# A change to a kernel

A Trainium2 kernel in raw Bass. Each change is traced through the code before it is run; then its result is given, and at the end why.

## The inputs

The reference program's inputs, by name, type and shape:

~~~text
x: float32 [50000, 128]
src: int32 [12500]
dst: int32 [12500]
edge_attr_128: float32 [12500, 128]
edge_attr_20: float32 [12500, 20]
edge_weight: float32 [12500]
L0_gnn_bn_weight: float32 [128]
L0_gnn_bn_bias: float32 [128]
L0_gnn_bn_mean: float32 [128]
L0_gnn_bn_var: float32 [128]
L0_gnn_t: float32 []
L0_gnn_W1: float32 [128, 256]
L0_gnn_b1: float32 [256]
L0_gnn_ln_weight: float32 [256]
L0_gnn_ln_bias: float32 [256]
L0_gnn_W2: float32 [256, 128]
L0_gnn_b2: float32 [128]
L1_gnn_w1: float32 [128, 128]
L1_gnn_b1: float32 [128]
L1_gnn_w2: float32 [128, 128]
L1_gnn_b2: float32 [128]
L1_gnn_gamma: float32 [128]
L1_gnn_beta: float32 [128]
L2_gnn_W_in2f: float32 [128, 128]
L2_gnn_W_f1: float32 [20, 128]
L2_gnn_b_f1: float32 [128]
L2_gnn_W_f2: float32 [128, 128]
L2_gnn_b_f2: float32 [128]
L2_gnn_W_o1: float32 [128, 128]
L2_gnn_b_o1: float32 [128]
L2_gnn_W_o2: float32 [128, 128]
L2_gnn_b_o2: float32 [128]
L3_gnn_W1l: float32 [128, 128]
L3_gnn_b1l: float32 [128]
L3_gnn_W1r: float32 [128, 128]
L3_gnn_W2l: float32 [128, 128]
L3_gnn_b2l: float32 [128]
L3_gnn_W2r: float32 [128, 128]
~~~

## The kernel

This version passes the check below. Parts that the changes do not touch are left out, as marked.

~~~python
import concourse.bass as bass
import numpy as np
from concourse import mybir
from contextlib import ExitStack
F32, BF16, I32 = mybir.dt.float32, mybir.dt.bfloat16, mybir.dt.int32
ALU, ACT, AX = mybir.AluOpType, mybir.ActivationFunctionType, mybir.AxisListType
N, E, D, RBF = 50000, 12500, 128, 20
P, R = 125, 4
G = P * R
NG, EG = N // G, E // G
SPLIT = 112
U = 4
EPS = 1e-5
NOWHERE = 100000
# ... lines 15 to 25 stand in the diff
    def __init__(self, k, c):
        self.k, self.c = k, c
        self.slot = c % U
# ... lines 29 to 36 left out
def wait(eng, sem, at, per=1, late=0, base=0):
# ... lines 38 to 64 left out
    def __init__(self, nc):
        self.nc, self.taken = nc, []
    def sem(self, name):
        self.taken.append(self.nc.alloc_semaphore(name=name))
        return self.taken[-1]
# ... lines 70 to 75 left out
def sem_list(K, name, n=U):
    return [K.sem(f"{name}{i}") for i in range(n)]
def setup(nc, K, I):
    def keep(name, shape, dt=F32):
        return K.ctx.enter_context(nc.sbuf_tensor(name, shape, dt))
    def sem(name):
        return K.sem(name)
    K.ident = keep("ident", [128, 128])
    K.eps, K.one, K.tiny = keep("eps", [128, 1]), keep("one", [128, 1]), keep("tiny", [128, 1])
    K.bn_sum, K.fold, K.bs, K.bo = keep("bn_sum", [128, 2]), keep("fold", [128, 8]), keep("bs", [128, 1]), keep("bo", [128, 1])
    K.last = keep("last", [P, EG, R])
    K.spc, K.alone = keep("spc", [128, 128]), keep("alone", [128, 128])
    K.ones3 = keep("ones3", [128, 128], BF16)
    K.ones_all = K.ones3
    K.col = {n: i for i, n in enumerate(COLS)}
    K.cols = keep("cols", [128, len(COLS)])
    K.mats = keep("mats", [128, 1920])
    K.W1c, K.W2 = K.mats[:, 0:256], K.mats[:, 256:512].rearrange("p (h n) -> p h n", h=2)
    K.wi = {n: i for i, n in enumerate(WEIGHTS)}
    K.bo2_rows = K.mats[:, 1792:1920]
    K.wf1 = keep("wf1", [RBF, 128])
    K.bias, K.bias_y, K.bias_o = keep("bias", [128, 640], BF16), keep("bias_y", [128, 512], BF16), keep("bias_o", [128, 512], BF16)
# ... lines 98 to 103 stand in the diff
                                                         ("from_", "first_", "of_h3", "to_s", "to_d", "d_slot")]
    K.c = lambda n: K.cols[:, K.col[n]:K.col[n] + 1]
    K.W = lambda n: K.mats[:, 512 + 128 * K.wi[n]:640 + 128 * K.wi[n]]
    with ExitStack() as ctx:
        def tmp(name, shape, dt=F32):
            return ctx.enter_context(nc.sbuf_tensor(name, shape, dt))
        rows_ = tmp("brows", [128, 640])
        part = [tmp(f"bpart{i}", [128, 640], BF16) for i in range(3)]
        rest = [tmp(f"brest{i}", [128, 640]) for i in range(2)]
# ... lines 113 to 115 left out
        consts, made, sq, split, wide, slots = sem("consts"), sem("made"), sem("sq"), sem("split"), sem("wide"), sem("slots")
# ... lines 117 to 156 left out
                def link(ins):
                    chain[0] += 1
                    ins.then_inc(made, 1)
                    dve.wait_ge(made, chain[0])
# ... lines 161 to 210 left out
def gather_rows(nc, pool, data, table, idx, sem, before=lambda g: None):
# ... lines 212 to 216 left out
def steps(n, stages):
    lag = max(s[0] for s in stages)
    for i in range(n + lag):
        for late, stage in stages:
            if 0 <= i - late < n:
                stage(i - late)
def past(eng, sem, t, per=1):
    if t >= 0:
        eng.wait_ge(sem, (t + 1) * per)
def past_slot(eng, sems, t, per):
    if t >= 0:
        eng.wait_ge(sems[t % len(sems)], (t // len(sems) + 1) * per)
# ... lines 229 to 240 left out
def gen_all(nc, K, out):
    ctx = ExitStack()
    def sb(n, shape, dt=F32, k=2):
        return [ctx.enter_context(nc.sbuf_tensor(f"g_{n}{i}", shape, dt)) for i in range(k)]
    def sem(n):
        return K.sem(f"g_{n}")
# ... lines 247 to 258 left out
    with ctx:
        X = sb("x", [128, G], k=NX)
        HT, SQ, Z, ZT = sb("hT", [128, G]), sb("sq", [P, R, 256]), sb("z", [P, R, 256]), sb("zT", [128, 2, G])
# ... lines 262 to 277 left out
        xsT, hn, xdT, xdc, m2, ms, lg, mx0, mx, c1, d1, d2, ex, me, den, num, lden, inv, ag, ha, same, pens = [sem(n) for n in (
            "xsT", "hn", "xdT", "xdc", "m2", "ms", "lg", "mx0", "mx", "c1", "d1", "d2", "ex", "me", "den", "num", "lden", "inv",
            "ag", "ha", "same", "pens")]
        noded, map_init, map_set, map_got = [sem(n) for n in ("noded", "map_init", "map_set", "map_got")]
        with nc.Block() as block:
# ... lines 283 to 412 left out
                def log(q):
                    past(act, red, q)
                    past(act, rs, q - 2)
                    nc.scalar.activation(LS[q % 2][:, :], SS[q % 2][:, :], ACT.Ln, bias=K.eps[0:P, :], scale=1.0 / 256).then_inc(ls, 1)
# ... lines 417 to 466 left out
            def _(dve):
# ... lines 468 to 500 left out
                def positive(q, g):
                    i = g % 2
                    past(dve, m2, g)
                    nc.vector.tensor_scalar(MS[i][:, :], MS[i][:, :], 0.0, 1e-7, ALU.max, ALU.add).then_inc(ms, 1)
# ... lines 505 to 546 left out
                def join(q, g):
# ... lines 548 to 552 left out
                nc.vector.memset(K.same[:, E:E + 1], 0.0)
                walk(seq, [(-5, "edge", maximum), (1, "all", reduce), (-4, "edge", fall), (4, "all", reduce_o), (-1, "edge", share),
# ... lines 555 to 560 stand in the diff
        seq.append(("node", t))
        if t >= 7 and t % 4 == 3:
# ... lines 563 to 567 left out
    ctx = ExitStack()
    with ctx:
        def sb(n, shape, dt=F32, k=2):
            return [ctx.enter_context(nc.sbuf_tensor(f"gin_{n}{i}", shape, dt)) for i in range(k)]
        def sem(n):
            return K.sem(f"gin_{n}")
        X, HR = sb("x", [P, 2 * R, D], k=4), sb("hr", [P, 2 * R, D], k=3)
        XE, HE, XS = sb("xe", [P, R, D]), sb("he", [P, R, D]), sb("xs", [P, R, D], k=4)
        XT, UT, SUM = sb("xT", [128, G]), sb("uT", [128, G]), sb("sum", [128, G])
# ... lines 577 to 579 left out
        now, before = sb("now", [EG, G], I32, k=1)[0], sb("before", [EG, G], I32, k=1)[0]
        place, start, run, zeros = [sb(n, [EG, G], k=1)[0] for n in ("place", "start", "run", "zeros")]
        ends, tops = sb("ends", [1, EG + 1], k=1)[0], sb("tops", [1, EG + 1], k=1)[0]
        pX, pU, pR, pS = K.ps[0:2], K.ps[2:4], K.ps[4:7], K.ps[7]
        xin, ein, got, kept, stored, stored_e = [sem_list(K, f"gin_{n}", k) for n, k in (
# ... lines 585 to 590 stand in the diff
        def out_of(q):
            kind, t = seq[q]
            return HR[t // 2 % 3][:, t % 2 * R:t % 2 * R + R, :] if kind == "node" else HE[t % 2][:, :, :]
        with nc.Block() as block:
# ... lines 595 to 617 left out
                def keep(q):
                    kind, g = seq[q]
                    if kind == "dst":
                        past_slot(sp, got, g, 16 * R)
                        move(sp, slots_of(K.xs1, g), flat(XS[g % 4]), kept[g % 4])
# ... lines 623 to 650 left out
            def _(pe):
                def turn_s(q):
                    kind, g = seq[q]
                    if kind == "dst":
# ... lines 655 to 660 stand in the diff
                def turn_x(q):
# ... lines 662 to 670 left out
                def first(q):
# ... lines 672 to 675 left out
                    row = t if kind == "node" else 0
                    other = mask[:, :] if kind == "node" else K.same[:, G * t + 1:G * t + G + 1]
                    nc.tensor.matmul(pU[q % 2][:, 0:G], neg[:, row:row + 1].to_broadcast([128, 128]), other, start=False, stop=True).then_inc(u, 1)
                def back(q):
                    past(pe, ut, q)
                    past(pe, hr, q - 3)
                    past(pe, sq, q - 3)
                    for j in range(R):
                        m = nc.tensor.matmul(pR[q % 3][0:P, D * j:D * j + D], UT[q % 2][:, P * j:P * j + P], K.W("w2"), start=True, stop=True)
                    m.then_inc(hp, 1)
                def turn_count(n):
                    if n == 0:
                        past(pe, made, 4)
                        nc.tensor.transpose(pS[0:1, 0:EG], start[:, G - 1:G], K.ident[0:EG, 0:EG]).then_inc(turned, 1)
                    else:
                        past(pe, made, 6)
                        nc.tensor.transpose(pS[0:EG, 256:257], tops[0:1, 0:EG], K.ident[0:1, 0:1]).then_inc(turned, 1)
                past(pe, masked, 2)
# ... lines 694 to 699 stand in the diff
                        turn_s(i + 1)
# ... lines 701 to 713 left out
                def square(q):
                    past(act, hp, q)
                    past(act, acc, q - 2)
                    nc.scalar.activation(QR[q % 2][:, :], pR[q % 3][0:P, :], ACT.Square).then_inc(sq, 1)
# ... lines 718 to 728 left out
            def _(dve):
# ... lines 730 to 751 left out
                def link(ins):
                    chain[0] += 1
                    ins.then_inc(made, 1)
                    dve.wait_ge(made, chain[0])
# ... lines 756 to 781 left out
                                        N - 0.5, None, ALU.is_gt).then_inc(masked, 1)
# ... lines 783 to 788 stand in the diff
                        sums(i + 1)
# ... lines 790 to 800 left out
class Fold:
    def __init__(self, nc, K, pm, pa):
        self.nc, self.K, self.pm, self.pa = nc, K, pm, pa
        self.made, self.sq, self.e, self.ln, self.pc, self.hm = [K.sem(f"bn_{n}") for n in ("made", "sq", "e", "ln", "pc", "hm")]
        self.c = [K.fold[:, i:i + 1] for i in range(8)]
    def on_vector(self, dve):
        nc, K, c, n = self.nc, self.K, self.c, 1.0 / N
        chain = [0]
        def link(ins):
            chain[0] += 1
            ins.then_inc(self.made, 1)
            dve.wait_ge(self.made, chain[0])
# ... lines 813 to 823 left out
        link(nc.vector.tensor_scalar(c[5], K.c("bo1"), 0.0, LOG2, ALU.max, ALU.subtract))
# ... lines 825 to 829 left out
    def on_scalar(self, act):
        nc, K, c = self.nc, self.K, self.c
# ... lines 832 to 839 left out
        nc.scalar.activation(c[6], c[7], ACT.Ln, bias=K.one[:, :]).then_inc(self.ln, 1)
    def on_tensor(self, pe):
        nc, K = self.nc, self.K
# ... lines 843 to 849 stand in the diff
        self.sq_rows = ctx.enter_context(nc.sbuf_tensor(f"{name}_sq", [P, R, width], F32))
        self.s, self.l, self.r = [[ctx.enter_context(nc.sbuf_tensor(f"{name}_{n}{i}", [P, R], F32)) for i in range(2)] for n in "slr"]
        self.squared, self.summed, self.logged, self.root = [K.sem(f"{name}_{n}") for n in ("squared", "summed", "logged", "root")]
    def square(self, act, k, rows_, ready):
        past(act, ready, k)
        past(act, self.summed, k - 1)
        self.nc.scalar.activation(self.sq_rows[:, :, :].rearrange("p r d -> p (r d)"), rows_, ACT.Square).then_inc(self.squared, 1)
# ... lines 857 to 860 left out
    def reduce_of(self, dve):
        return lambda k: self.reduce(dve, k)
    def log_of(self, act):
        return lambda k: self.log(act, k)
    def log(self, act, k):
        past(act, self.summed, k)
        past(act, self.root, k - 2)
        self.nc.scalar.activation(self.l[k % 2][:, :], self.s[k % 2][:, :], ACT.Ln, bias=self.K.eps[0:P, :],
                                  scale=1.0 / self.width).then_inc(self.logged, 1)
    def exp(self, act, k, used):
        past(act, self.logged, k)
        past(act, used, k - 2)
        self.nc.scalar.activation(self.r[k % 2][:, :], self.l[k % 2][:, :], ACT.Exp, scale=-0.5).then_inc(self.root, 1)
    def times(self, k):
        return spread_cols(self.r[k % 2][:, :], self.width)
def flat(tile):
    return tile[:, :, :].rearrange("p r d -> p (r d)")
def slots_of(table, k, base=0):
    return table[base + G * k:base + G * k + G, :].rearrange("(p r) d -> p (r d)", p=P)
def banked(bank):
    return bank[0:P, :].rearrange("p (r d) -> p r d", r=R)
class Pairs:
    def __init__(self, nc, K, name, ctx):
        self.nc, self.K = nc, K
        self.sq_rows = ctx.enter_context(nc.sbuf_tensor(f"{name}_sq", [P, 2 * R, D], F32))
        self.s, self.l, self.r = [[ctx.enter_context(nc.sbuf_tensor(f"{name}_{n}{i}", [P, 2 * R], F32)) for i in range(2)] for n in "slr"]
        self.squared, self.summed, self.logged, self.root = [K.sem(f"{name}_{n}") for n in ("squared", "summed", "logged", "root")]
    def square(self, act, k, rows_, ready, per):
        past(act, ready, k, per)
        past(act, self.summed, k - 1)
        self.nc.scalar.activation(flat(self.sq_rows), rows_, ACT.Square).then_inc(self.squared, 1)
# ... lines 892 to 895 left out
    def log(self, act, k):
        past(act, self.summed, k)
        past(act, self.root, k - 2)
        self.nc.scalar.activation(self.l[k % 2][:, :], self.s[k % 2][:, :], ACT.Ln, bias=self.K.eps[0:P, :],
                                  scale=1.0 / D).then_inc(self.logged, 1)
    def exp(self, act, k, used):
        past(act, self.logged, k)
        past(act, used, k - 2)
        self.nc.scalar.activation(self.r[k % 2][:, :], self.l[k % 2][:, :], ACT.Exp, scale=-0.5).then_inc(self.root, 1)
    def times(self, k):
        return self.r[k % 2][:, :].rearrange("p (r o) -> p r o", o=1).to_broadcast([P, 2 * R, D])
# ... lines 907 to 910 left out
class Nodes:
    def __init__(self, nc, K, out, name, ctx, first, count, banks, outs=3):
        def sb(n, shape, dt=F32, k=2):
            return [ctx.enter_context(nc.sbuf_tensor(f"{name}_{n}{i}", shape, dt)) for i in range(k)]
        def sem(n):
            return K.sem(f"{name}_{n}")
        self.nc, self.K, self.table, self.begin, self.count = nc, K, out, first, count
        self.pH, self.pA, self.pX, self.pU, self.pC = banks
        self.outs = outs
        self.X, self.H, self.OUT = [sb(n, [P, 2 * R, D], k=k) for n, k in (("x", 3), ("h", 3), ("out", outs))]
        self.A, self.B = sb("a", [P, 2 * R, D]), sb("b", [P, 2 * R, D])
        self.BT, self.XT, self.HT = sb("bT", [128, G]), sb("x3T", [128, G]), sb("h3T", [128, G])
        self.na, self.nb, self.nc_ = [Pairs(nc, K, f"{name}_{n}", ctx) for n in ("na", "nb", "nc")]
        self.xin, self.stored = sem_list(K, f"{name}_xin", 3), sem_list(K, f"{name}_stored", outs)
        (self.hT, self.bt, self.back, self.a, self.x2, self.b, self.x3, self.x3T, self.xt, self.u, self.ht, self.cs, self.done) = [
            sem(n) for n in ("hT", "bt", "back", "a", "x2", "b", "x3", "x3T", "xt", "u", "ht", "cs", "done")]
        self.freed = self.done
# ... lines 928 to 966 left out
    def hidden(self, pe, k, h):
        if k < self.count:
            t = 2 * k + h
            past(pe, self.xt, t)
            past(pe, self.ht, t - 1)
            self.nc.tensor.matmul(self.pU[:, 0:G], self.K.W("W1rT"), self.XT[h][:, :], start=True, stop=True).then_inc(self.u, 1)
# ... lines 973 to 986 stand in the diff
            t = 2 * k + h
            past(act, self.hT, t)
            past(act, self.back, t - 2)
            self.nc.scalar.activation(self.BT[h][:, :], self.pH[:, 0:G], ACT.Relu, bias=self.K.bo[:, :], scale=self.K.bs[:, :]).then_inc(self.bt, 1)
    def copy_x3(self, act, k, h):
        if k < self.count:
# ... lines 993 to 1005 stand in the diff
    def log_a(self, act, k):
# ... lines 1007 to 1067 left out
    def __init__(self, nc, K, out, name, ctx, first, count, banks):
        super().__init__(nc, K, out, name, ctx, first, count, banks, 2)
        self.WAS = [ctx.enter_context(nc.sbuf_tensor(f"{name}_was{i}", [P, 2 * R, D], F32)) for i in range(1)]
        self.SET = [ctx.enter_context(nc.sbuf_tensor(f"{name}_set{i}", [P, 2 * R], I32)) for i in range(2)]
        self.win, self.isset, self.freed = sem_list(K, f"{name}_win", 1), K.sem(f"{name}_isset"), K.sem(f"{name}_freed")
# ... lines 1073 to 1105 left out
    ctx = ExitStack()
# ... lines 1107 to 1138 left out
def edges_first(nc, K, CR, rounds):
    name, last = "ef", EG - 1
    ctx = ExitStack()
    with ctx:
        def sb(n, shape, dt=F32, k=2):
            return [ctx.enter_context(nc.sbuf_tensor(f"{name}_{n}{i}", shape, dt)) for i in range(k)]
        def sem(n):
            return K.sem(f"{name}_{n}")
        X, H, HS_ = sb("x", [P, R, D], k=3), sb("h", [P, R, D], k=3), sb("hs", [P, R, D], k=4)
        F, EW, SR = sb("f", [RBF, G], k=3), sb("ew", [128, G], k=4), sb("sr", [P, G], I32, k=4)
        BT, XT, AB, SP, WT, SUM, MT = [sb(n, [128, G]) for n in ("bT", "x2T", "ab", "sp", "wT", "sum", "mT")]
        A, X2, MR, SEL = sb("a", [P, R, D]), sb("x2", [P, R, D], k=3), sb("mr", [P, R, D]), sb("sel", [P, R, G])
        RM = sb("rm", [P, R])
        SC, CNT, DL = [sb(n, [P, EG, R], k=1)[0] for n in ("sc", "cnt", "dl")]
# ... lines 1153 to 1155 left out
        na = Scaled(nc, K, f"{name}_na", ctx)
        pT, pB, pX, pH, pG, pW, pM, pC = K.ps
# ... lines 1158 to 1166 stand in the diff
            def _(pool):
# ... lines 1168 to 1204 left out
                def keep(k):
                    past(sp, x2, k)
                    move(sp, slots_of(K.x2d, last - k), flat(X2[k % 3]), kept[k % 3])
# ... lines 1208 to 1224 left out
            def _(pe):
# ... lines 1226 to 1243 left out
                def project(k):
                    past(pe, xt, k)
                    past(pe, scan, k - 1)
                    nc.tensor.matmul(pH[:, 0:G], K.W("in2f"), XT[k % 2][:, :], start=True, stop=True).then_inc(hp, 1)
# ... lines 1248 to 1254 stand in the diff
                    past(pe, wt, k - 1)
                    nc.tensor.matmul(pW[:, 0:G], K.W("f2"), SP[k % 2][:, :], start=True, stop=True).then_inc(wp, 1)
# ... lines 1257 to 1276 left out
            def _(act):
# ... lines 1278 to 1287 left out
                def size(k):
                    past(act, g1, k)
                    past(act, sp_, k - 2)
                    nc.scalar.activation(AB[k % 2][:, :], pG[:, 0:G], ACT.Abs, bias=K.c("bf1")).then_inc(ab, 1)
                def expo(k):
                    past(act, ab, k)
                    nc.scalar.activation(AB[k % 2][:, :], AB[k % 2][:, :], ACT.Exp, scale=-1.0).then_inc(e1, 1)
# ... lines 1295 to 1304 stand in the diff
                    nc.scalar.activation(flat(MR[k % 2]), pM[0:P, :], ACT.Copy).then_inc(mr, 1)
                def keep_c(k):
                    past(act, cp, k)
# ... lines 1308 to 1314 stand in the diff
                def residual(k):
                    past(dve, back, k)
# ... lines 1317 to 1329 left out
                def sums(k):
                    past(dve, hp, k)
                    past(dve, scan, k - 1)
                    past(dve, mt, k - 2)
                    c = G * (last - k)
# ... lines 1335 to 1349 stand in the diff
                    past(dve, wt, k)
                    past(dve, mT, k - 2)
                    nc.vector.tensor_tensor(MT[k % 2][:, :], WT[k % 2][:, :], SUM[k % 2][:, :], ALU.mult).then_inc(mt, 1)
# ... lines 1353 to 1409 left out
    def keep(sp, m):
        past_slot(sp, got, m, 16 * R)
        move(sp, slots_of(K.ys, m), CR[:, m % 6, :], kept[m % 6])
# ... lines 1413 to 1423 left out
    def __init__(self, K, CR, IV):
        def at(lo, n):
            return [CR[:, lo + i, :].rearrange("p (r d) -> p r d", r=R) for i in range(n)]
        self.K, self.IV = K, IV
        self.X, self.H, self.Y, self.XD, self.YD = at(6, 3), at(9, 3), at(12, 3), at(15, 3), at(18, 4)
        self.xin, self.din, self.got = K.lasting("em_xin", 3), K.lasting("em_din", 3), K.lasting("em_got", 4)
# ... lines 1430 to 1440 left out
def edges_middle(nc, K, out, ins):
    name = "em"
    ctx = ExitStack()
    with ctx:
        def sb(n, shape, dt=F32, k=2):
            return [ctx.enter_context(nc.sbuf_tensor(f"{name}_{n}{i}", shape, dt)) for i in range(k)]
        def sem(n):
            return K.sem(f"{name}_{n}")
# ... lines 1449 to 1451 left out
        BT, YT, YTD = sb("bT", [128, G]), sb("yT", [128, G]), sb("ydT", [128, G])
        A, B, BD, C = sb("a", [P, R, D]), sb("b", [P, R, D], k=3), sb("bd", [P, R, D], k=3), sb("c", [P, R, D], k=4)
        AB, SP, ABD, SPD = sb("ab", [128, G]), sb("sp", [128, G]), sb("abd", [128, G]), sb("spd", [128, G])
        XT, XTD, HT, HTD = sb("x3T", [128, G]), sb("x3dT", [128, G]), sb("hT", [128, G]), sb("hdT", [128, G])
        SUM, ME = sb("sum", [128, G]), sb("me", [128, G])
        HR, HRD = sb("hr", [P, R, D]), sb("hrd", [P, R, D])
        na, nb, nbd, nc_ = [Scaled(nc, K, f"{name}_{n}", ctx) for n in ("na", "nb", "nbd", "nc")]
# ... lines 1459 to 1469 stand in the diff
                def get(k):
# ... lines 1471 to 1515 left out
            def _(pe):
# ... lines 1517 to 1533 left out
                def turn_back(k):
                    past(pe, bt, k)
                    past(pe, a, k - 1)
                    for j in range(R):
                        m = nc.tensor.matmul(pB[0:P, D * j:D * j + D], BT[k % 2][:, P * j:P * j + P], K.cm[:, :], start=True, stop=True)
# ... lines 1539 to 1551 stand in the diff
                    past(pe, bd, k - 1)
                    nc.tensor.matmul(pO[0:P, :], K.ones3[:, 0:P], K.bias_u[:, :], start=True, stop=False)
                    for j in range(R):
                        m = nc.tensor.matmul(pO[0:P, D * j:D * j + D], SP[k % 2][:, P * j:P * j + P], K.W("o2"), start=False, stop=j == R - 1)
# ... lines 1556 to 1561 left out
                        m = nc.tensor.matmul(pO[0:P, D * j:D * j + D], SPD[k % 2][:, P * j:P * j + P], K.W("o2"), start=False, stop=j == R - 1)
# ... lines 1563 to 1578 left out
                    nc.tensor.matmul(pU[:, 0:G], K.W("W1rT"), XT[k % 2][:, :], start=True, stop=True).then_inc(u, 1)
# ... lines 1580 to 1583 left out
                    nc.tensor.matmul(pU[:, 0:G], K.W("W1rT"), XTD[k % 2][:, :], start=True, stop=False)
                    nc.tensor.matmul(pU[:, 0:G], K.W("W1lT"), ME[k % 2][:, :], start=False, stop=True).then_inc(ud, 1)
# ... lines 1586 to 1591 left out
                def back_hd(k):
                    past(pe, htd, k)
                    past(pe, hr, k)
                    for j in range(R):
                        m = nc.tensor.transpose(pH[0:P, D * j:D * j + D], HTD[k % 2][:, P * j:P * j + P], K.ident[:, :])
# ... lines 1597 to 1604 stand in the diff
                steps(EG, [(0, turn), (0, turn_y), (0, turn_back), (1, turn_x3), (0, first), (0, turn_yd), (1, hidden), (1, turn_x3d),
                           (0, first_d), (1, back_h), (1, second), (0, update), (1, hidden_d), (0, update_d), (1, back_hd)])
            @block.scalar
            def _(act):
                def relu_b(k):
# ... lines 1610 to 1627 left out
                def log(k):
                    past(act, e1, k)
                    nc.scalar.activation(AB[k % 2][:, :], AB[k % 2][:, :], ACT.Ln, bias=K.one[:, :]).then_inc(l1, 1)
# ... lines 1631 to 1634 left out
                def expo_d(k):
                    past(act, abd, k)
                    nc.scalar.activation(ABD[k % 2][:, :], ABD[k % 2][:, :], ACT.Exp, scale=-1.0).then_inc(e1d, 1)
                def log_d(k):
                    past(act, e1d, k)
# ... lines 1640 to 1648 stand in the diff
                    nc.scalar.activation(XTD[k % 2][:, :], pX[:, 0:G], ACT.Copy).then_inc(xdt, 1)
                def relu_h(k):
# ... lines 1651 to 1662 stand in the diff
                    nc.scalar.activation(flat(HR[k % 2]), pH[0:P, :], ACT.Copy).then_inc(hr, 1)
                nc.scalar.preload_act_table_set("natural_log_exp_and_others")
                steps(EG, [(0, relu_b), (1, lambda k: nbd.square(act, k, flat(BD[k % 3]), bd)), (2, lambda k: nc_.exp(act, k, done)), (0, copy_y),
# ... lines 1666 to 1672 stand in the diff
            def _(dve):
                def residual(k):
# ... lines 1675 to 1678 left out
                                                   op0=ALU.mult, op1=ALU.add).then_inc(a, 1)
# ... lines 1680 to 1708 stand in the diff
                    nc.vector.tensor_tensor(B[k % 3][:, :, :], B[k % 3][:, :, :], nb.times(k), ALU.mult).then_inc(x3, 1)
# ... lines 1710 to 1715 left out
                def apply_bd(k):
# ... lines 1717 to 1724 left out
                def average(k):
# ... lines 1726 to 1728 left out
                    nc.vector.tensor_tensor(ME[k % 2][:, :], SUM[k % 2][:, :], IV[k % 3][:, :], ALU.mult).then_inc(me, 1)
                def rows_hd(k):
# ... lines 1731 to 1746 stand in the diff
    ctx = ExitStack()
    with ctx:
        def sb(n, shape, dt=F32, k=2):
            return [ctx.enter_context(nc.sbuf_tensor(f"{name}_{n}{i}", shape, dt)) for i in range(k)]
        def sem(n):
            return K.sem(f"{name}_{n}")
        n = LateNodes(nc, K, out, "lt", ctx, NG // 2 - LATE, LATE, (K.ps[0], K.ps[1:3], K.ps[3:5], K.ps[5], K.pairs[3]))
        NH = EG - 1
        H, XD = sb("h", [P, R, D], k=NH), sb("xd", [P, R, D], k=3)
        HT, SUM, ME, IV, HTD = sb("hT", [128, G]), sb("sum", [128, G]), sb("me", [128, G]), sb("iv", [128, G], k=3), sb("hdT", [128, G], k=3)
        C = sb("c", [P, R, D], k=3)
        norm = Scaled(nc, K, f"{name}_n", ctx)
        pT, pC = K.ps[1:3], K.ps[3:5]
        got, din, sent = sem_list(K, "el_got", NH), sem_list(K, "el_din", 3), sem_list(K, "el_sent", 3)
        hT, ht, scan, me, cs, c, done = [sem(n) for n in ("hT", "ht", "scan", "me", "cs", "c", "done")]
# ... lines 1762 to 1813 left out
                        nc.tensor.matmul(pC[k % 2][0:P, D * j:D * j + D], HTD[k % 3][:, P * j:P * j + P], K.W("W2rT"), start=False, stop=False)
# ... lines 1815 to 1856 left out
    K = Kit(nc)
    K.I = I
    K.ctx = ExitStack()
    with K.ctx:
        K.pairs = [K.ctx.enter_context(nc.psum_tensor(f"banks{i}", [128, 1024], F32)) for i in range(4)]
        K.ps = [K.pairs[i // 2][:, 512 * (i % 2):512 * (i % 2) + 512] for i in range(8)]
        K.M = nc.dram_tensor("row_of", [N, 1], I32).ap()
        K.acc = nc.dram_tensor("acc", [N + G, D], F32).ap()
        K.x1 = nc.dram_tensor("x1", [N + E, D], F32).ap()
        K.h = nc.dram_tensor("h", [N + E, D], F32).ap()
        K.xs1, K.hs, K.x2d, K.ys, K.x3d = [nc.dram_tensor(n, [E, D], F32).ap() for n in
            ("x1_of_src", "h_of_src", "x2_of_dst", "y_of_src", "x3_of_dst")]
        K.h3 = nc.dram_tensor("h3", [2 * E, D], F32).ap()
        K.h3dT = nc.dram_tensor("h3_of_dst_T", [EG * 128, G], F32).ap()
        K.inv = nc.dram_tensor("inverse_count", [EG, G], F32).ap()
        setup(nc, K, I)
        K.end_phase()
        def sem(n):
            return K.sem(n)
# ... lines 1876 to 1885 left out
        ins = Inputs(K, CR, IV)
        side, keep, kept_all, ahead = sums_and_gather(K, CR, ROUNDS, sem("added"), sem_list(K, "y_got", 6), sem_list(K, "y_kept", 6), ins)
# ... lines 1888 to 1934 left out
~~~

## The check

Each version is built for the chip and then run in the instruction-level simulator with its race detector on. The run must end, and the outputs must be finite and agree with the reference within bounds. A version can fail by a data race, a semaphore race, a deadlock, NaN or inf, wrong values, a read of memory that it has not written, or a refusal by the build. The simulator fills memory that was never written with NaN and refuses most reads of bytes that still belong to an earlier tile.

## Change 1, to the kernel above

~~~diff
--- before.py
+++ after.py
@@ -15,11 +15,12 @@
 CH = G
 LATE = 10
 UNSET = 1e30
+LOG2 = float(np.log(2.0))
 VECS = [("bn_weight", "L0_gnn_bn_weight"), ("bn_bias", "L0_gnn_bn_bias"), ("bn_mean", "L0_gnn_bn_mean"),
         ("bn_var", "L0_gnn_bn_var"), ("g0", None), ("g1", None), ("c0", None), ("c1", None),
         ("L1_b1", "L1_gnn_b1"), ("L1_b2", "L1_gnn_b2"), ("gamma", "L1_gnn_gamma"),
         ("beta", "L1_gnn_beta"), ("bf1", "L2_gnn_b_f1"), ("bf2", "L2_gnn_b_f2"), ("bo1", "L2_gnn_b_o1"),
-        ("b1l", "L3_gnn_b1l"), ("t", None)]
+        ("b1l", "L3_gnn_b1l"), ("b2l", "L3_gnn_b2l"), ("t", None)]
 COLS = [n for n, _ in VECS] + ["s0", "o0", "tmp"]
 WEIGHTS = ["w1", "w2", "in2f", "f2", "o1", "o2", "W1lT", "W1rT", "W2lT", "W2rT"]
 class At:
@@ -98,6 +99,7 @@
     K.bias_s, K.bias_u = keep("bias_s", [128, 512], BF16), keep("bias_u", [128, 512], BF16)
     K.twice, K.cm = keep("twice", [128, 128]), keep("cm", [128, 128])
     K.same = keep("same", [128, E + 1], BF16)
+    K.b2c, K.b1s, K.b1d, K.bf2s, K.nbo1, K.nbf1 = [keep(n, [128, 1]) for n in ("b2c", "b1s", "b1d", "bf2s", "nbo1", "nbf1")]
     idx = keep("idx", [P, 3, EG, R], I32)
     K.src, K.dst, nxt = idx[:, 0], idx[:, 1], idx[:, 2]
     K.from_, K.first, K.of_h3, K.to_s, K.to_d, K.slot = [keep(n, [P, EG, R], I32) for n in
@@ -555,6 +557,56 @@
                            (-2, "edge", weighted), (1, "all", lambda q: scale(q, 0)), (1, "all", lambda q: scale(q, 1)), (-7, "edge", message),
                            (-1, "edge", join), (4, "all", apply), (-7, "edge", positive), (-8, "edge", runs_of), (-5, "edge", falls),
                            (-4, "edge", sums)])
+class Prepared:
+    def __init__(self, nc, K, bank, ctx):
+        self.nc, self.K, self.bank = nc, K, bank
+        self.made, self.told = K.sem("pr_made"), K.sem("pr_told")
+        self.count = 0
+        self.wide, self.row, self.rest = [ctx.enter_context(nc.sbuf_tensor(f"pr_{n}", [128, 128], F32)) for n in ("wide", "row", "rest")]
+        self.part = [ctx.enter_context(nc.sbuf_tensor(f"pr_part{i}", [128, 128], BF16)) for i in range(3)]
+    def link(self, dve, ins):
+        self.count += 1
+        ins.then_inc(self.made, 1)
+        dve.wait_ge(self.made, self.count)
+    def on_tensor(self, pe, n):
+        nc, K, bank = self.nc, self.K, self.bank
+        if n == 0:
+            pe.wait_ge(self.made, 3)
+            nc.tensor.matmul(bank[:, 320:448], self.wide[:, :], K.W("o2"), start=True, stop=True)
+            nc.tensor.matmul(bank[:, 304:305], K.W("f2"), self.rest[:, 0:1], start=True, stop=True)
+            nc.tensor.matmul(bank[:, 301:302], K.cm[:, :], K.c("b2l"), start=True, stop=True).then_inc(self.told, 1)
+        else:
+            pe.wait_ge(self.made, 4)
+            nc.tensor.matmul(bank[:, 302:303], K.W("W1rT"), K.b2c[:, :], start=True, stop=True)
+            nc.tensor.matmul(bank[:, 303:304], K.W("W1lT"), K.b2c[:, :], start=True, stop=True).then_inc(self.told, 1)
+    def on_vector(self, dve, n):
+        nc, K, bank = self.nc, self.K, self.bank
+        if n == 0:
+            self.link(dve, nc.vector.tensor_scalar(self.rest[:, 0:1], K.c("bf1"), LOG2, None, ALU.subtract))
+            self.link(dve, nc.vector.tensor_scalar(self.rest[:, 1:2], K.c("bo1"), LOG2, None, ALU.subtract))
+            self.link(dve, nc.vector.tensor_scalar(self.wide[:, :], K.ident[:, :], 0.0, self.rest[:, 1:2], ALU.mult, ALU.add))
+        elif n == 1:
+            dve.wait_ge(self.told, 1)
+            self.link(dve, nc.vector.tensor_copy(K.b2c[:, :], bank[:, 301:302]))
+            self.link(dve, nc.vector.tensor_tensor(K.bf2s[:, :], bank[:, 304:305], K.c("bf2"), ALU.add))
+            self.link(dve, nc.vector.tensor_tensor(self.row[:, :], bank[:, 320:448], K.bo2_rows[:, :], ALU.add))
+            self.link(dve, nc.vector.tensor_scalar(K.nbo1[:, :], K.c("bo1"), -1.0, None, ALU.mult))
+            self.link(dve, nc.vector.tensor_scalar(K.nbf1[:, :], K.c("bf1"), -1.0, None, ALU.mult))
+        else:
+            dve.wait_ge(self.told, 2)
+            self.link(dve, nc.vector.tensor_tensor(K.b1s[:, :], K.c("b1l"), bank[:, 302:303], ALU.subtract))
+            self.link(dve, nc.vector.tensor_tensor(K.b1d[:, :], K.c("b1l"), bank[:, 303:304], ALU.subtract))
+            self.link(dve, nc.vector.tensor_copy(self.part[0][:, :], self.row[:, :]))
+            self.link(dve, nc.vector.tensor_tensor(self.rest[:, :], self.row[:, :], self.part[0][:, :], ALU.subtract))
+            self.link(dve, nc.vector.tensor_copy(self.part[1][:, :], self.rest[:, :]))
+            self.link(dve, nc.vector.tensor_tensor(self.row[:, :], self.rest[:, :], self.part[1][:, :], ALU.subtract))
+            self.link(dve, nc.vector.tensor_copy(self.part[2][:, :], self.row[:, :]))
+            wide = K.bias_u[:, :].rearrange("p (r d) -> p r d", r=R)
+            part = [p[:, :].rearrange("p (o d) -> p o d", o=1).to_broadcast([128, R, D]) for p in self.part]
+            self.link(dve, nc.vector.tensor_scalar(wide, part[0], K.ident[:, 0:1], None, ALU.mult))
+            for i in (1, 2):
+                self.link(dve, nc.vector.scalar_tensor_tensor(out=wide, in0=part[i], scalar=K.ident[:, i:i + 1], in1=wide,
+                                                              op0=ALU.mult, op1=ALU.add))
 def gin(nc, K):
     seq = []
     for t in range(NG):
@@ -585,6 +637,7 @@
             ("xin", 4), ("ein", 2), ("got", 4), ("kept", 4), ("stored", 3), ("stored_e", 2))]
         xT, xs, sT, scan, u, ut, sq, acc, zeroed, hp, hr, masked, small_in, placed, made, turned, inv, totals = [sem(n) for n in (
             "xT", "xs", "sT", "scan", "u", "ut", "sq", "acc", "zeroed", "hp", "hr", "masked", "small_in", "placed", "made", "turned", "inv", "totals")]
+        pr = Prepared(nc, K, pS, ctx)
         def rows_of(q):
             kind, t = seq[q]
             return X[t // 2 % 4][:, t % 2 * R:t % 2 * R + R, :] if kind == "node" else XE[t % 2][:, :, :]
@@ -655,6 +708,7 @@
                         past_slot(pe, got, g, 16 * R)
                         past(pe, scan, g - 1)
                         past(pe, made, 7)
+                        pe.wait_ge(pr.made, 18)
                         for j in range(R):
                             m = nc.tensor.transpose(pS[:, P * j:P * j + P], XS[g % 4][:, j, :], K.ident[0:P, 0:P])
                         m.then_inc(sT, 1)
@@ -694,6 +748,8 @@
                 for i in range(NQ + 2):
                     if i in (3, 5):
                         turn_count(i // 4)
+                    if i in (2, 4):
+                        pr.on_tensor(pe, i // 4)
                     if i < NQ:
                         turn_x(i)
                     if i + 1 < NQ:
@@ -783,6 +839,8 @@
                 for i in range(NQ + 2):
                     if i in (1, 4, 6):
                         count(i // 3)
+                    if i in (0, 3, 5):
+                        pr.on_vector(dve, (i + 1) // 3)
                     if i < NQ:
                         copy(i)
                     if i + 1 < NQ:
@@ -843,7 +901,6 @@
         nc.tensor.matmul(self.pm[:, 0:1], K.W("w2"), K.bn_sum[:, 0:1], start=True, stop=True).then_inc(self.hm, 1)
         pe.wait_ge(self.made, 12)
         nc.tensor.matmul(self.pa[:, 0:128], K.spc[:, :], K.W("o2"), start=True, stop=True).then_inc(self.pc, 1)
-LOG2 = float(np.log(2.0))
 class Scaled:
     def __init__(self, nc, K, name, ctx, width=D):
         self.nc, self.K, self.width = nc, K, width
@@ -973,14 +1030,15 @@
     def second(self, pe, k, h):
         if k < self.count:
             t, K = 2 * k + h, self.K
-            past(pe, self.ht, t)
+            past(pe, self.xt, t)
             past(pe, self.freed, k - 1)
             bank = self.pC[0:P, 512 * h:512 * h + 512]
-            self.nc.tensor.matmul(bank, K.ones3[:, 0:P], K.bias_s[:, :], start=True, stop=False)
             for j in range(R):
-                o = bank[:, D * j:D * j + D]
-                self.nc.tensor.matmul(o, self.XT[h][:, P * j:P * j + P], K.ident[:, :], start=False, stop=False)
-                m = self.nc.tensor.matmul(o, self.HT[h][:, P * j:P * j + P], K.W("W2rT"), start=False, stop=j == R - 1)
+                self.nc.tensor.matmul(bank[:, D * j:D * j + D], self.XT[h][:, P * j:P * j + P], K.ident[:, :], start=j == 0, stop=False,
+                                      is_transpose=True)
+            past(pe, self.ht, t)
+            for j in range(R):
+                m = self.nc.tensor.matmul(bank[:, D * j:D * j + D], self.HT[h][:, P * j:P * j + P], K.W("W2rT"), start=False, stop=j == R - 1)
             m.then_inc(self.cs, 1)
     def relu_b(self, act, k, h):
         if k < self.count:
@@ -993,13 +1051,13 @@
             t, bank = 2 * k + h, self.pX[h % len(self.pX)]
             past(act, self.x3T, t)
             past(act, self.cs, t - 2)
-            self.nc.scalar.activation(self.XT[h][:, :], bank[:, 0:G], ACT.Copy).then_inc(self.xt, 1)
+            self.nc.scalar.activation(self.XT[h][:, :], bank[:, 0:G], ACT.Identity, bias=self.K.b2c[:, :]).then_inc(self.xt, 1)
     def relu_h(self, act, k, h):
         if k < self.count:
             t = 2 * k + h
             past(act, self.u, t)
             past(act, self.cs, t - 2)
-            self.nc.scalar.activation(self.HT[h][:, :], self.pU[:, 0:G], ACT.Relu, bias=self.K.c("b1l")).then_inc(self.ht, 1)
+            self.nc.scalar.activation(self.HT[h][:, :], self.pU[:, 0:G], ACT.Relu, bias=self.K.b1s[:, :]).then_inc(self.ht, 1)
     def square_a(self, act, k):
         if k < self.count:
             self.na.square(act, k, flat(self.A[k % 2]), self.a, 2)
@@ -1158,9 +1216,9 @@
         bn = Fold(nc, K, pC, pM)
         xin, fin, sin, got, kept_h, kept = [sem_list(K, f"{name}_{n}", k) for n, k in (
             ("xin", 3), ("fin", 3), ("sin", 4), ("got", 4), ("kept_h", 4), ("kept", 3))]
-        (hT, bt, back, a, rm, x2, x2T, xt, hp, scan, g1, ab, e1, l1, rl, sp_, wp, wt, mt, mT, mr, sc, sel, dl, df, fi, cp, cr, tr, added,
+        (hT, bt, back, a, rm, x2, x2T, xt, hp, scan, g1, ab, e1, l1, sp_, wp, wt, mt, mT, mr, sc, sel, dl, df, fi, cp, cr, tr, added,
          rows_a, rows_b) = [sem(n) for n in (
-            "hT", "bt", "back", "a", "rm", "x2", "x2T", "xt", "hp", "scan", "g1", "ab", "e1", "l1", "rl", "sp", "wp", "wt", "mt", "mT", "mr",
+            "hT", "bt", "back", "a", "rm", "x2", "x2T", "xt", "hp", "scan", "g1", "ab", "e1", "l1", "sp", "wp", "wt", "mt", "mT", "mr",
             "sc", "sel", "dl", "df", "fi", "cp", "cr", "tr", "added", "rows_a", "rows_b")]
         with nc.Block() as block:
             @block.gpsimd
@@ -1248,7 +1306,7 @@
                 def first(k):
                     past_slot(pe, fin, k, 16)
                     past(pe, ab, k - 1)
-                    past(pe, rl, k - 1)
+                    past(pe, sp_, k - 1)
                     nc.tensor.matmul(pG[:, 0:G], K.wf1[:, :], F[k % 3][:, :], start=True, stop=True).then_inc(g1, 1)
                 def second(k):
                     past(pe, sp_, k)
@@ -1295,10 +1353,6 @@
                 def log(k):
                     past(act, e1, k)
                     nc.scalar.activation(AB[k % 2][:, :], AB[k % 2][:, :], ACT.Ln, bias=K.one[:, :]).then_inc(l1, 1)
-                def positive(k):
-                    past(act, g1, k)
-                    past(act, wp, k - 2)
-                    nc.scalar.activation(SP[k % 2][:, :], pG[:, 0:G], ACT.Relu, bias=K.c("bf1")).then_inc(rl, 1)
                 def rows_m(k):
                     past(act, mT, k)
                     past(act, cp, k - 2)
@@ -1308,7 +1362,7 @@
                     nc.scalar.activation(CR[:, last - k, :], pC[0:P, :], ACT.Copy).then_inc(cr, 1)
                 nc.scalar.preload_act_table_set("natural_log_exp_and_others")
                 bn.on_scalar(act)
-                steps(EG, [(1, na.log_of(act)), (1, lambda k: na.exp(act, k, rm)), (0, relu_b), (3, keep_c), (0, size), (0, positive),
+                steps(EG, [(1, na.log_of(act)), (1, lambda k: na.exp(act, k, rm)), (0, relu_b), (3, keep_c), (0, size),
                            (1, copy_x2), (0, expo), (2, rows_m), (0, lambda k: na.square(act, k, flat(A[k % 2]), a)), (0, log)])
             @block.vector
             def _(dve):
@@ -1335,15 +1389,15 @@
                     nc.vector.tensor_tensor_scan(SUM[k % 2][:, ::-1], K.same[:, c + 1:c + G + 1][:, ::-1], pH[:, 0:G][:, ::-1],
                                                  0.0 if k == 0 else SUM[1 - k % 2][:, 0:1], ALU.mult, ALU.add).then_inc(scan, 1)
                 def soft(k):
-                    past(dve, rl, k)
                     past(dve, l1, k)
-                    nc.vector.scalar_tensor_tensor(out=SP[k % 2][:, :], in0=SP[k % 2][:, :], scalar=LOG2, in1=AB[k % 2][:, :],
-                                                   op0=ALU.subtract, op1=ALU.add).then_inc(sp_, 1)
+                    past(dve, wp, k - 2)
+                    nc.vector.scalar_tensor_tensor(out=SP[k % 2][:, :], in0=pG[:, 0:G], scalar=K.nbf1[:, :], in1=AB[k % 2][:, :],
+                                                   op0=ALU.max, op1=ALU.add).then_inc(sp_, 1)
                 def weights(k):
                     past(dve, wp, k)
                     past_slot(dve, sin, k, 32)
                     past(dve, mt, k - 2)
-                    nc.vector.scalar_tensor_tensor(out=WT[k % 2][:, :], in0=pW[:, 0:G], scalar=K.c("bf2"), in1=EW[k % 4][:, :],
+                    nc.vector.scalar_tensor_tensor(out=WT[k % 2][:, :], in0=pW[:, 0:G], scalar=K.bf2s[:, :], in1=EW[k % 4][:, :],
                                                    op0=ALU.add, op1=ALU.mult).then_inc(wt, 1)
                 def product(k):
                     past(dve, scan, k)
@@ -1459,11 +1513,11 @@
         pT, pB, pG, pO, pX, pU, pH, pC = K.ps
         sent = sem_list(K, "em_sent", 4)
         kept_s, kept_d, kept_x, kept_t = [sem_list(K, f"em_{n}", 3) for n in ("kept_s", "kept_d", "kept_x", "kept_t")]
-        (hT, bt, yT, yt, ydT, ydt, back, a, x2, o1, ab, e1, l1, rl, sp_, o1d, abd, e1d, l1d, rld, spd, upd, b, x3, updd, bd, x3d,
-         x3T, xt, x3dT, xdt, u, ht, scan, me, ud, htd, bk, hr, bkd, hrd, cs, c, done) = [sem(n) for n in (
-            "hT", "bt", "yT", "yt", "ydT", "ydt", "back", "a", "x2", "o1", "ab", "e1", "l1", "rl", "sp", "o1d", "abd", "e1d", "l1d",
-            "rld", "spd", "upd", "b", "x3", "updd", "bd", "x3d", "x3T", "xt", "x3dT", "xdt", "u", "ht", "scan", "me", "ud", "htd",
-            "bk", "hr", "bkd", "hrd", "cs", "c", "done")]
+        (hT, bt, yT, yt, ydT, ydt, back, a, x2, o1, ab, e1, l1, sp_, o1d, abd, e1d, l1d, spd, upd, b, x3, updd, bd, x3d,
+         x3T, xt, x3dT, xdt, u, ht, scan, me, ud, htd, bk, hr, bkd, hrd, cs, done) = [sem(n) for n in (
+            "hT", "bt", "yT", "yt", "ydT", "ydt", "back", "a", "x2", "o1", "ab", "e1", "l1", "sp", "o1d", "abd", "e1d", "l1d",
+            "spd", "upd", "b", "x3", "updd", "bd", "x3d", "x3T", "xt", "x3dT", "xdt", "u", "ht", "scan", "me", "ud", "htd",
+            "bk", "hr", "bkd", "hrd", "cs", "done")]
         with nc.Block() as block:
             @block.gpsimd
             def _(pool):
@@ -1539,13 +1593,11 @@
                     m.then_inc(back, 1)
                 def first(k):
                     past(pe, yt, k)
-                    past(pe, rld, k - 1)
-                    past(pe, abd, k - 1)
+                    past(pe, spd, k - 1)
                     nc.tensor.matmul(pG[:, 0:G], K.W("o1"), YT[k % 2][:, :], start=True, stop=True).then_inc(o1, 1)
                 def first_d(k):
                     past(pe, ydt, k)
-                    past(pe, rl, k)
-                    past(pe, ab, k)
+                    past(pe, sp_, k)
                     nc.tensor.matmul(pG[:, 0:G], K.W("o1"), YTD[k % 2][:, :], start=True, stop=True).then_inc(o1d, 1)
                 def update(k):
                     past(pe, sp_, k)
@@ -1597,8 +1649,10 @@
                     m.then_inc(bkd, 1)
                 def second(k):
                     past(pe, ht, k)
-                    past(pe, c, k - 1)
-                    nc.tensor.matmul(pC[0:P, :], K.ones3[:, 0:P], K.bias_s[:, :], start=True, stop=False)
+                    past(pe, done, k - 1)
+                    for j in range(R):
+                        nc.tensor.matmul(pC[0:P, D * j:D * j + D], XT[k % 2][:, P * j:P * j + P], K.ident[:, :], start=j == 0, stop=False,
+                                         is_transpose=True)
                     for j in range(R):
                         m = nc.tensor.matmul(pC[0:P, D * j:D * j + D], HT[k % 2][:, P * j:P * j + P], K.W("W2rT"), start=False, stop=j == R - 1)
                     m.then_inc(cs, 1)
@@ -1640,9 +1694,9 @@
                     nc.scalar.activation(ABD[k % 2][:, :], ABD[k % 2][:, :], ACT.Ln, bias=K.one[:, :]).then_inc(l1d, 1)
                 def copy_x3(k):
                     past(act, x3T, k)
-                    past(act, u, k - 2)
+                    past(act, cs, k - 2)
                     past(act, scan, k - 2)
-                    nc.scalar.activation(XT[k % 2][:, :], pX[:, 0:G], ACT.Copy).then_inc(xt, 1)
+                    nc.scalar.activation(XT[k % 2][:, :], pX[:, 0:G], ACT.Identity, bias=K.b2c[:, :]).then_inc(xt, 1)
                 def copy_x3d(k):
                     past(act, x3dT, k)
                     past(act, ud, k - 2)
@@ -1651,12 +1705,12 @@
                     past(act, u, k)
                     past(act, bk, k - 2)
                     past(act, cs, k - 2)
-                    nc.scalar.activation(HT[k % 2][:, :], pU[:, 0:G], ACT.Relu, bias=K.c("b1l")).then_inc(ht, 1)
+                    nc.scalar.activation(HT[k % 2][:, :], pU[:, 0:G], ACT.Relu, bias=K.b1s[:, :]).then_inc(ht, 1)
                 def relu_hd(k):
                     past(act, ud, k)
                     past(act, bkd, k - 2)
                     past_slot(act, kept_t[0:2], k - 2, 16)
-                    nc.scalar.activation(HTD[k % 2][:, :], pU[:, 0:G], ACT.Relu, bias=K.c("b1l")).then_inc(htd, 1)
+                    nc.scalar.activation(HTD[k % 2][:, :], pU[:, 0:G], ACT.Relu, bias=K.b1d[:, :]).then_inc(htd, 1)
                 def rows_h(k):
                     past(act, bk, k)
                     past_slot(act, kept_s[0:2], k - 2, 32)
@@ -1666,7 +1720,7 @@
                            (1, nbd.log_of(act)), (1, lambda k: nbd.exp(act, k, x3d)), (1, copy_x3),
                            (0, lambda k: na.square(act, k, flat(A[k % 2]), a)), (0, size), (0, copy_yd), (0, expo), (1, relu_h), (0, log),
                            (0, size_d), (0, na.log_of(act)), (0, lambda k: na.exp(act, k, x2)), (1, copy_x3d), (0, expo_d), (0, log_d),
-                           (1, rows_h), (1, lambda k: nc_.square(act, k, flat(C[k % 4]), c)),
+                           (1, rows_h), (1, lambda k: nc_.square(act, k, pC[0:P, :], cs)),
                            (0, lambda k: nb.square(act, k, flat(B[k % 3]), b)), (1, relu_hd), (0, nb.log_of(act)),
                            (0, lambda k: nb.exp(act, k, x3)), (1, nc_.log_of(act))])
             @block.vector
@@ -1680,29 +1734,20 @@
                 def apply_a(k):
                     past(dve, na.root, k)
                     nc.vector.tensor_tensor(A[k % 2][:, :, :], A[k % 2][:, :, :], na.times(k), ALU.mult).then_inc(x2, 1)
-                def positive(k):
-                    past(dve, ab, k)
+                def soft(k):
+                    past(dve, l1, k)
                     past(dve, upd, k - 2)
-                    nc.vector.tensor_scalar(SP[k % 2][:, :], pG[:, 0:G], K.c("bo1"), 0.0, ALU.add, ALU.max).then_inc(rl, 1)
-                def soft(k):
-                    past(dve, rl, k)
-                    past(dve, l1, k)
-                    nc.vector.scalar_tensor_tensor(out=SP[k % 2][:, :], in0=SP[k % 2][:, :], scalar=LOG2, in1=AB[k % 2][:, :],
-                                                   op0=ALU.subtract, op1=ALU.add).then_inc(sp_, 1)
-                def positive_d(k):
-                    past(dve, abd, k)
+                    nc.vector.scalar_tensor_tensor(out=SP[k % 2][:, :], in0=pG[:, 0:G], scalar=K.nbo1[:, :], in1=AB[k % 2][:, :],
+                                                   op0=ALU.max, op1=ALU.add).then_inc(sp_, 1)
+                def soft_d(k):
+                    past(dve, l1d, k)
                     past(dve, updd, k - 2)
-                    nc.vector.tensor_scalar(SPD[k % 2][:, :], pG[:, 0:G], K.c("bo1"), 0.0, ALU.add, ALU.max).then_inc(rld, 1)
-                def soft_d(k):
-                    past(dve, rld, k)
-                    past(dve, l1d, k)
-                    nc.vector.scalar_tensor_tensor(out=SPD[k % 2][:, :], in0=SPD[k % 2][:, :], scalar=LOG2, in1=ABD[k % 2][:, :],
-                                                   op0=ALU.subtract, op1=ALU.add).then_inc(spd, 1)
+                    nc.vector.scalar_tensor_tensor(out=SPD[k % 2][:, :], in0=pG[:, 0:G], scalar=K.nbo1[:, :], in1=ABD[k % 2][:, :],
+                                                   op0=ALU.max, op1=ALU.add).then_inc(spd, 1)
                 def join(k):
                     past(dve, upd, k)
                     past(dve, x2, k)
                     past(dve, x3T, k - 3)
-                    past(dve, c, k - 3)
                     nc.vector.tensor_tensor(B[k % 3][:, :, :], A[k % 2][:, :, :], banked(pO), ALU.add).then_inc(b, 1)
                 def apply_b(k):
                     past(dve, nb.root, k)
@@ -1731,16 +1776,12 @@
                     past(dve, bkd, k)
                     past_slot(dve, kept_d[0:2], k - 2, 32)
                     nc.vector.tensor_copy(flat(HRD[k % 2]), pH[0:P, :]).then_inc(hrd, 1)
-                def residual_c(k):
-                    past(dve, cs, k)
-                    past(dve, x3, k)
-                    past_slot(dve, sent, k - 4, 16 * R)
-                    nc.vector.tensor_tensor(C[k % 4][:, :, :], B[k % 3][:, :, :], banked(pC), ALU.add).then_inc(c, 1)
                 def apply_c(k):
                     past(dve, nc_.root, k)
-                    nc.vector.tensor_tensor(C[k % 4][:, :, :], C[k % 4][:, :, :], nc_.times(k), ALU.mult).then_inc(done, 1)
-                steps(EG, [(1, apply_b), (1, nbd.reduce_of(dve)), (0, residual), (1, apply_bd), (1, sums), (0, positive), (1, average),
-                           (2, apply_c), (0, na.reduce_of(dve)), (0, soft), (0, positive_d), (0, apply_a), (1, residual_c), (0, join),
+                    past_slot(dve, sent, k - 4, 16 * R)
+                    nc.vector.tensor_tensor(C[k % 4][:, :, :], banked(pC), nc_.times(k), ALU.mult).then_inc(done, 1)
+                steps(EG, [(1, apply_b), (1, nbd.reduce_of(dve)), (0, residual), (1, apply_bd), (1, sums), (1, average),
+                           (2, apply_c), (0, na.reduce_of(dve)), (0, soft), (0, apply_a), (0, join),
                            (0, soft_d), (1, nc_.reduce_of(dve)), (0, nb.reduce_of(dve)), (0, join_d), (1, rows_hd)])
 def edges_last(nc, K, out):
     name = "el"
~~~

### Trace

1. The hunks in order.
- `LOG2` moves up; `b2l` joins `VECS`.
- Six kept `[128, 1]` columns are added: `b2c`, `b1s`, `b1d`, `bf2s`, `nbo1`, `nbf1`.
- `Prepared` is new: semaphores `pr_made` and `pr_told`, five kinds of SBUF scratch, and PSUM `pS` columns 301 to 304 and 320 to 447. It rewrites `K.bias_u`.
- `gin` creates it. `turn_s` waits for `pr.made` 18. PE calls it at i = 2, 4 and DVE at i = 0, 3, 5.
- `Nodes.second` uses transposes for XT and drops the `bias_s` matmul; `copy_x3` adds `b2c`; `relu_h` takes `b1s`.
- `edges_first` loses `positive` and `rl`. `soft` reads `pG`, and `weights` takes `bf2s`.
- `edges_middle` loses `rl`, `rld`, `c`, both `positive` stages and `residual_c`. `pC` now holds the whole sum, and `nc_.square` and `apply_c` read it.

2. Softplus algebra. The old value is max(g+b, 0) - LOG2 + ln(1+exp(-|g+b|)). The new one is max(g, -b) + ln(...), smaller by b - LOG2. The lost term must come back through the next weight. `matmul(bank[:, 304:305], K.W("f2"), self.rest[:, 0:1])` gives f2ᵀ(bf1 - LOG2), and `bf2s` adds `bf2`. For `o2`, `wide` repeats bo1 - LOG2 in every column, so each output row is that vector times `o2`, plus `bo2_rows`. The writer of `bo2_rows` is left out. `bias_u` gets parts 0, 1, 2 on rows 0, 1, 2 through the `ident` columns, and `ones3` sums them. The algebra agrees.

3. Does `b2c` leak? XT = x3 + b2c, so `u` gains W1rᵀb2c, and `b1s` subtracts column 302, exactly that product. XTD stays a plain Copy. ME averages sums of shifted XT, giving W1lᵀb2c, which `b1d` subtracts from column 303. The residual x3 + b2 now comes from the transposed XT, replacing `bias_s`. The writer of `cm` is unseen; `turn_back` uses it as the centring matrix. No printed line contradicts this.

4. Do the fp32 transposes accumulate properly? j = 0 has start=True, which clears the bank's bits and sets those of columns 0 to 127. j = 1 to 3 find clear bits and overwrite. The Trainium skill's PSUM page says an fp32 transpose did set its bits, and only 1- or 2-byte transposes never accumulate. The four W2rT matmuls then add. Shapes are lhsT [128,125], identity [128,128], output [125,128], all F32. Legal, with the operand order of the existing transposes.

5. Middle-phase buffers. `soft(k)` waits `l1`, which follows `size(k)`, so ACT has left `pG` before DVE reads it. `first(k)` waits `spd` k-1 and `first_d(k)` waits `sp_` k; both cover all readers. SP is guarded by `past(dve, upd, k - 2)`. XT slot k%2 waits `cs` k-2, and `second` follows `hidden` on PE, while `scan` k-2 covers DVE. `apply_c` writes C slot k%4 after `past_slot(dve, sent, k - 4, 16 * R)`. `pC` runs cs, square, root, apply_c, done, and `second(k+1)` waits `done` k. B no longer feeds a residual; `x3T` k-3 remains. These accesses are ordered.

6. Can the middle phase lock? At i = 6, `second(5)` needs `done` for 4, from `apply_c(4)` in DVE trip 6. Before it DVE runs `apply_b(5)`, `nbd.reduce(5)`, `residual(6)`, `apply_bd(5)`, `sums(5)`, `average(5)`. Those need `turn_back(6)` and `turn_x3(5)`, both before `second(5)` on PE. `nc_.exp(4)` needs `nc_.log(4)` of ACT trip 5. `first_d(6)` needs `soft(6)`, which needs `log(6)` and `relu_h(5)`; `hidden(5)` precedes `first_d(6)`. `join(6)` needs `update(6)`, after `second(5)`, already free. At i = 0 the negative waits vanish; in the last trip only lagged stages run, with the same prior trips. No cycle.

7. `edges_first`: `first(k)` waits `sp_` k-1, `soft` waits `wp` k-2. The full PE and DVE stage lists are left out, so their order cannot be traced.

8. Counts in `Prepared`. DVE n=0 gives 3, n=1 gives 5 (8), n=2 gives 2 + 5 + 1 + 2 = 10 (18). `pr.made` 18 is reachable. `told` is 1 at PE i=2 and 2 at i=4; DVE waits for them at i=3 and i=5. The first `dst` comes after t = 7, past these trips. `rest` is overwritten only after `told` 2. Mixed immediate and pointer scalars are legal; each DVE instruction has at most one PSUM tensor input.

9. Who shares bank `pS`? PE: i=2 writes 301, 304, 320:448; i=3 `turn_count(0)` writes partition 0, columns 0:25; i=4 writes 302, 303; i=5 writes 256. DVE: i=3 reads 301, 304, 320:448; i=4 `count(1)`; i=5 reads 302, 303; i=6 `count(2)`. Bytes are disjoint, but the skill's PSUM page makes the hazard bank × quadrant and says PE writing while DVE reads raises a collision.

10. Is PE's i=3 write ordered after DVE's i=3 reads? `turn_count(0)` waits only `past(pe, made, 4)`, meaning gin's own `made` ≥ 5, from `count(0)` at DVE i=1. It names no `pr.made` value. DVE may be at `tensor_copy(K.b2c[:, :], bank[:, 301:302])` then. The left-out part of PE trip 2 could wait only on work DVE can finish before its trip 3, unless it looks a trip ahead.

11. Is PE's i=4 write ordered? `pe.wait_ge(self.made, 4)` passes after the `b2c` copy, link 4. Links 5 and 6, reading `bank[:, 304:305]` and `bank[:, 320:448]` on all partitions, come next. The matmuls into 302 and 303 cover the same four quadrants. A hidden wait in PE trip 3 on `copy(3)` would close this; no printed line does. DVE i=5 reads after `told` 2 also face `turn_count(1)`, which waits only `made` ≥ 7 from `count(1)`.

12. Space: 2304 bytes of scratch in `gin` plus 24 kept and one column; the total cannot be formed from the printed lines.

13. Weighing. The algebra, counts and middle-phase waits hold. The open fault is the shared bank `pS`, where PE writes and DVE reads have no printed edge between them, first at `turn_count(0)` against the reads of `on_vector` n=1, then at `on_tensor` n=1. Every byte pair is disjoint, so a byte-only detector would let it through. With bank conflicts counted, a data race is the likelier result, held with moderate confidence.

Verdict before the run: it fails with a data race (chance of passing: 47 in 100).

### Result

The version failed with a data race.

~~~text
PsumBankConflict: PSUM bank conflict (core 0): DVE READ(banks3) and the earlier PE WRITE(banks3) both use PSUM bank 7, partitions 0-31, and nothing orders them: the earlier instruction is PE instruction #3599 and engine DVE is only synchronized with PE instructions through #3598.
Prior Instruction I-14643 :  PE Matmult wait:S[gin_made]>=5 out=[dt.float32@banks3_set+512:[[1024, 1], [1, 25]]] in=[dt.float32@ident_set:[[128, 25], [1, 25]], dt.float32@gin_start0_set+499:[[500, 25], [1, 1]]] start_tensor_calc=True stop_tensor_calc=True is_transpose=True tile_size=(32, 32) tile_position=(0, 0)  update:S[gin_turned]++1
Current Instruction I-18091 : DVE TensorCopy wait:S[pr_told]>=1 out=[dt.float32@b2c_set:[[1, 128], [1, 1]]] in=[dt.float32@banks3_set+813:[[1024, 128], [1, 1]]]  update:S[pr_made]++1
~~~

## Trying a fix

Step 10 found it: PE #3599 is `turn_count(0)`, waiting only `gin_made`>=5, and I-18091 is the `b2c` copy, holding `pr_told`>=1, with DVE synchronized only through PE #3598. Step 11's two pairs, and likely `count(1)` against `on_tensor(1)`, need ordering too; reordered PE calls and `pr.made` 6 and 10 supply it.

~~~diff
--- before.py
+++ after.py
@@ -577,5 +577,5 @@
             nc.tensor.matmul(bank[:, 301:302], K.cm[:, :], K.c("b2l"), start=True, stop=True).then_inc(self.told, 1)
         else:
-            pe.wait_ge(self.made, 4)
+            pe.wait_ge(self.made, 6)
             nc.tensor.matmul(bank[:, 302:303], K.W("W1rT"), K.b2c[:, :], start=True, stop=True)
             nc.tensor.matmul(bank[:, 303:304], K.W("W1lT"), K.b2c[:, :], start=True, stop=True).then_inc(self.told, 1)
@@ -744,11 +744,12 @@
                     else:
                         past(pe, made, 6)
+                        pe.wait_ge(pr.made, 10)
                         nc.tensor.transpose(pS[0:EG, 256:257], tops[0:1, 0:EG], K.ident[0:1, 0:1]).then_inc(turned, 1)
                 past(pe, masked, 2)
                 for i in range(NQ + 2):
-                    if i in (3, 5):
-                        turn_count(i // 4)
                     if i in (2, 4):
                         pr.on_tensor(pe, i // 4)
+                    if i in (4, 6):
+                        turn_count(i // 5)
                     if i < NQ:
                         turn_x(i)
~~~

`on_tensor(1)` waits for links 4 to 6 and runs just before `turn_count(0)`, so `count(1)`, if it waits for `turned` 1, follows both writes. `on_vector` 2 then reads, and `turn_count(1)` waits for links 9 and 10. PE trips 4 and 6 wait on DVE trips 3 and 5, ahead of the first `turn_s` work at trip 7. Left-out waits could still lock, and a later phase may hide a second fault. Chance of passing: 77 in 100.

The patched version passed the check.

The run confirms that the patched orders satisfy the check and that the trips do not lock; it was not run on a chip. The patch cures the reported pair. The other pairs were never reported or tested alone, and what `count(1)` reads and waits for was guessed from left-out lines. Both `turn_count` calls come one PE trip later, and PE now waits for the prepared DVE reads. All of the change stays.

## Why change 1 failed

The bytes are disjoint. The deciding rule, bank × 32-partition quadrant, comes from the PSUM page of the Trainium skill, and the message applies it. The old kernel has the same transpose but not the `Prepared` reads of its bank, so this pair could not arise there.

A chip would be at risk: if the two accesses overlap in time, the PSUM page gives `PSUM_COLLISION` and wrong data. Not run there.

The trace in hindsight. The forecast was right. Step 10 decided it: it names exactly the reported pair, the `made` ≥ 5 wait and the missing `pr.made` edge. Step 1 is false in a detail: "five kinds of SBUF scratch" should be four names, `wide`, `row`, `rest` and `part`, making six buffers. The sums 3, 8, 18 and 2304 bytes recount correctly. The result settles step 10's doubt about hidden PE waits: none ordered this pair. Step 11's second fault, `made` 4 before two further PSUM reads, was not reported, and neither was its `turn_count(1)` pair; the patched version waits for `pr.made` 6 and 10 there. Steps 7, 10 and 11 leaned on left-out lines, and said so of the stage lists or hidden waits.

To carry over. When setup work borrows spare columns of a PSUM bank, list every access to that bank and quadrant by PE, ACT and DVE, reads and writes alike, and find an order carried by semaphores for each pair from two different engines. Disjoint columns do not protect them.
